# A change to a kernel

A Trainium2 kernel in raw Bass. Each change is traced through the code before it is run; then its result is given, and at the end why.

## The inputs

From the reference program:

~~~python
kernel_name = 'mk_early_fusion_embed_d1_tok_img256_r4_a2ace6'
~~~

The reference program's inputs, by name, type and shape:

~~~text
x: float32 [8, 64, 64, 64]
x_txt: int32 [8, 128]
L0_tok_Wq: float32 [64, 64]
L0_tok_bq: float32 [64]
L0_tok_Wk: float32 [64, 64]
L0_tok_bk: float32 [64]
L0_tok_Wv: float32 [64, 64]
L0_tok_bv: float32 [64]
L0_tok_Wo: float32 [64, 64]
L0_tok_bo: float32 [64]
L0_txt_shared_embedding: float32 [12504, 64]
L0_txt_hash_weights_table: float32 [25000, 2]
L0_attn_Wf: float32 [64, 512]
L0_attn_Uf: float32 [128, 512]
L0_attn_bf: float32 [512]
L0_attn_Wb: float32 [64, 512]
L0_attn_Ub: float32 [128, 512]
L0_attn_bb: float32 [512]
L0_attn_Wd: float32 [256, 512]
L0_attn_Ud: float32 [128, 512]
L0_attn_bd: float32 [512]
L0_attn_Wo: float32 [128, 64]
L0_attn_bo: float32 [64]
L0_ffn_attention_mask: float32 [8, 1, 1, 1024]
L0_ffn_wr: float32 [64, 1]
L0_ffn_br: float32 [1]
L0_ffn_w1: float32 [64, 256]
L0_ffn_b1: float32 [256]
L0_ffn_w2: float32 [256, 64]
L0_ffn_b2: float32 [64]
~~~

## The kernel

This version passes the check below. Parts that the changes do not touch are left out, as marked.

~~~python
from contextlib import ExitStack
import concourse.bass as bass
from concourse import mybir
F32 = mybir.dt.float32
F16 = mybir.dt.float16
BF16 = mybir.dt.bfloat16
I32 = mybir.dt.int32
ALU = mybir.AluOpType
ACT = mybir.ActivationFunctionType
AX = mybir.AxisListType
B, D, W = 8, 64, 64
GS, NH = 8, 8
T_IMG, T_TXT = (W // GS) ** 2, 128
T = T_IMG + T_TXT
# ... lines 15 to 18 left out
TOK = T * B
CH_T = 16
CC = CH_T * B
CHUNKS = T // CH_T
TXT_CHUNKS = T_TXT // CH_T
IMG_CHUNKS = T_IMG // CH_T
HALF = T // 2
KEEP = max(1, int(0.5 * T)) - 1
# ... lines 27 to 32 left out
H_SCALE = 2.0 ** 15
U_SCALE = 2.0 ** 4
X_SCALE = 2.0 ** 12
W_SCALE = H_SCALE * U_SCALE / X_SCALE
SEED_SCALE = 2.0 ** 5
SEED_IDENT = H_SCALE * U_SCALE / SEED_SCALE
Z_ACT = 0.5 / (H_SCALE * U_SCALE)
NEG = -30000.0
ROOT_MAGIC = float(0x5f3759df)
GELU_C, GELU_S = 0.044715, 0.7978845608028654
# ... lines 43 to 65 left out
EARLY = 2
BLOCKS = PAIRS * 4
def build(nc, xg, xt, ids, table, hashw, packa, packb, packc, biasx, maskc, out):
    with ExitStack() as ctx:
        def sb(name, shape, dt=F32):
            return ctx.enter_context(nc.sbuf_tensor(name, shape, dt))
# ... lines 72 to 79 left out
        mk = sb("mk", [2, 640], F16)
# ... lines 81 to 125 left out
        irt, iru, i_three = [sb(n, [128, 1]) for n in ("irt", "iru", "i_three")]
        ett, etu, e_three = [sb(n, [128, TXT_CHUNKS // 2]) for n in ("ett", "etu", "e_three")]
        XK = sb("XK", [128, TOK], F16)
        XC = sb("XC", [128, TOK], F16)
        WK = sb("WK", [128, 2 * 512], F16)
        WC = sb("WC", [128, 2 * 512], F16)
        ident16 = sb("ident16", [128, 128], F16)
        Ua = sb("Ua", [128, 3 * 512], F16)
        Ul = sb("Ul", [128, 3 * 512], F16)
        Wda = sb("Wda", [128, 2 * 512], F16)
        Wdl = sb("Wdl", [128, 2 * 512], F16)
        G = [sb(f"G{d}", [128, 2, 5, B]) for d in range(2)]
        prod = [sb(f"prod{d}", [128, 2, B]) for d in range(2)]
        osc = [sb(f"osc{d}", [128, B]) for d in range(2)]
# ... lines 140 to 145 stand in the diff
        sq = sb("sq", [D, CC])
        cen = sb("cen", [D, CC])
        var, var_nh, rstd, rt, ru, three_half = [sb(n, [128, 1]) for n in ("var", "var_nh", "rstd", "rt", "ru", "three_half")]
        xn = sb("xn", [65, CC])
# ... lines 150 to 156 stand in the diff
        parts = sb("parts", [128, CC])
        ab = sb("ab", [128, CHUNKS * 128])
        wcol = sb("wcol", [HALF, 2 * B])
        beats = [[sb(f"beats{j}{i}", [HALF, HALF * B], BF16) for i in range(2)] for j in range(2)]
        equal = [sb(f"equal{j}", [HALF, HALF * B], BF16) for j in range(2)]
        tie = [sb(f"tie{j}", [HALF, HALF * B], BF16) for j in range(2)]
        ones16 = sb("ones16", [HALF, 2], BF16)
        keep = sb("keep", [128, CHUNKS])
        fin = sb("fin", [128, CHUNKS, D])
        zA, zB, p_small, p_a, p_b, p_x0, p_x1, p_t = [psum(n) for n in (
            "zA", "zB", "p_small", "p_a", "p_b", "p_x0", "p_x1", "p_t")]
        p_x = [p_x0, p_x1]
        s_ca, s_cu, s_ce, s_cd, s_cl, s_cb, s_cc, s_bias, s_mask, s_ids = [sem("s_" + n) for n in (
            "ca", "cu", "ce", "cd", "cl", "cb", "cc", "bias", "mask", "ids")]
        s_xg = [sem(f"s_xg{i}") for i in range(BUFS)]
        s_xt = [sem(f"s_xt{i}") for i in range(BUFS)]
        L = {n: [sem(f"s_{n}{d}") for d in range(2)] for n in (
            "zgfi zo gates ogate prod cell osc tanhc ha hfull hb".split())}
        S = {n: sem("s_" + n) for n in (
            "consts qsum q_mm qm k_mm qk score_mm negmax exp rsum pt_mm pt y_mm yrow yt_mm ys_up ys_down o_mm h1 "
            "m2_mm m2 btok ident16 wk wc ua ul bias_hi bias_lo "
# ... lines 178 to 184 stand in the diff
        AHEAD = STRIPS - 2
        STEADY = range(-3, AHEAD)
        UP, DOWN = slice(0, D), slice(D, 128)
        def after(queue, semaphore, count):
            if count > 0:
                queue.wait_ge(semaphore, count)
        def g_block(ap, n):
            return ap.rearrange("p (n c) -> p n c", n=n)[:, :, 0:128]
        def fio_blocks(ap, n):
            return ap.rearrange("p (n c) -> p n c", n=n)[:, :, 128:512]
        def strip_queries(n):
            return qsum[:, n * 32:n * 32 + 32]
        def txt_cols(tile, rows, j):
            return tile[rows, T_IMG * B + j * 512:T_IMG * B + j * 512 + 512]
        p_cen = p_x1
        ROOTS = slice(TXT_CHUNKS // 2, TXT_CHUNKS + EARLY)
        LATE = range(EARLY, IMG_CHUNKS)
        BESIDE_CHUNKS = 4
        CENTRE_AT = {EARLY: (19, 20), EARLY + 1: (53, 54)}
        SPREAD_AT = {EARLY: (34, 35), EARLY + 1: (67, 68)}
        def decoder_weights(n):
            net, g, half = n // 8, n % 8 // 2, n % 2
            c = slice(g * 128 + half * 64, g * 128 + half * 64 + 64)
            src = A(("Ud", "Wd0", "Wd1")[net])[:, c]
            at = (2 * 512 if net == 0 else (net - 1) * 512) + c.start
            high, low = (Ua, Ul) if net == 0 else (Wda, Wdl)
            return src, high[:, at:at + 64], low[:, at:at + 64], (2.0 if g == 0 else 1.0) * U_SCALE
# ... lines 212 to 219 stand in the diff
            return wcol[:, 8 * j:8 * j + 8].rearrange("p (o b) -> p o b", o=1).broadcast_to([HALF, n, B])
        def tb(ap):
            return ap[:, :].rearrange("p (t b) -> p t b", b=B)
        def earlier(lo, hi):
            return A("before", HALF)[:, lo:hi].rearrange("p (t o) -> p t o", o=1).broadcast_to([HALF, hi - lo, B])
        STORE_CHUNKS = 3
        BEATS = 7
        def store(queue, c):
            k0, k1 = STORE_CHUNKS * c, STORE_CHUNKS * (c + 1)
            queue.wait_ge(S["fin"], k1)
            queue.dma_start(out[k0 * CC:k1 * CC, :].rearrange("(k p) d -> p k d", p=128),
                            fin[:, k0:k1, :]).then_inc(S["out"], 16)
        @block.sync
# ... lines 233 to 268 left out
        def _(pool):
# ... lines 270 to 299 left out
            for k in range(2):
                c = slice(k * B, k * B + B)
                h_(pool.tensor_tensor(hx[:, c], hp[:, c], idf[:, :], ALU.subtract))
                h_(pool.tensor_tensor(hx[:, c], hx[:, c], small[:, :], ALU.mult))
            h_(pool.tensor_tensor(hp[:, :], hp[:, :], hx[:, :], ALU.subtract))
# ... lines 305 to 307 left out
            def gathers(k0, k1, landed):
                for k in reversed(range(k0, k1)):
                    for h in range(2):
                        pool.indirect_dma_start(
                            out=emb[:, h, k, :], out_offset=None, in_=table,
                            in_offset=bass.IndirectOffsetOnAxis(ap=hidx[:, h * B + k:h * B + k + 1], axis=0)
                        ).then_inc(landed, 16)
                    pool.indirect_dma_start(
                        out=hwt[:, k, :], out_offset=None, in_=hashw,
                        in_offset=bass.IndirectOffsetOnAxis(ap=widx[:, k:k + 1], axis=0)
# ... lines 318 to 326 left out
            def text_centred(n, j):
# ... lines 328 to 331 left out
                pool.tensor_tensor(txtn[:, c, :], txt[:, c, :],
                                   tmean[:, c].rearrange("p (b o) -> p b o", o=1).broadcast_to([128, half, D]),
                                   ALU.subtract).then_inc(S["tcen"], 1)
# ... lines 335 to 337 left out
            for d in range(2):
                pool.memset(G[d][:, :, 0:4, :], 0.0).then_inc(L["gates"][d], 1)
                pool.memset(G[d][:, :, 4, :], 0.0).then_inc(L["ogate"][d], 1)
                pool.memset(ha[d][:, :], 0.0).then_inc(L["ha"][d], 1)
                pool.memset(hb[d][:, :], 0.0).then_inc(L["hb"][d], 1)
# ... lines 343 to 366 left out
            pool.tensor_scalar(A("Wo"), A("Wo"), 1.0 / H_SCALE, None, ALU.mult).then_inc(S["small_w"], 1)
# ... lines 368 to 402 left out
            pool.wait_ge(S["equal"], 3)
            pool.tensor_tensor(tb(tie[1]), tb(equal[1]), earlier(0, HALF), ALU.mult).then_inc(S["pool_beats"], 1)
        @block.tensor
        def _(pe):
            def mm(o, l, r, start=True, stop=True):
                return pe.matmul(o, l, r, start=start, stop=stop, skip_group_check=True)
            def query(n):
                pe.wait_ge(S["qsum"], n + 1)
                after(pe, S["qm"], n)
                mm(p_small[:, 0:32], A("wq"), strip_queries(n)).then_inc(S["q_mm"], 1)
            def query_key(n):
                pe.wait_ge(S["qm"], n + 1)
                after(pe, S["qk"], n)
                mm(p_a[:, :], A("wk"), qm[:, :]).then_inc(S["k_mm"], 1)
            def scores(n):
                pe.wait_ge(S["qk"], n + 1)
                after(pe, S["exp"], n)
                mm(p_b[:, :], mk[:, 0:128], mk[:, 128:640], stop=False)
                for j in range(4):
                    for p in range(PAIRS):
                        r = j * PAIRS + p
                        last = mm(p_b[32 * p:32 * p + 32, j * 128:j * 128 + 128], qk[:, 32 * r:32 * r + 32],
# ... lines 425 to 432 left out
            def pixel_sums(n):
# ... lines 434 to 436 left out
                for j in range(4):
                    for p in range(PAIRS):
                        r = j * PAIRS + p
                        last = mm(zA[32 * p:32 * p + 32, j * 128:j * 128 + 128],
# ... lines 441 to 449 left out
            def attn_out(n):
                after(pe, S["h1"], n)
                for e in range(2):
                    mm(zB[0:D, 32 * e:32 * e + 32], A(f"res{e}"), strip_queries(n), start=(e == 0), stop=False)
# ... lines 454 to 457 left out
                for q in range(4):
                    last = mm(zB[0:D, 0:64], M2[:, q * 64:q * 64 + 64], ysb[:, q * 64:q * 64 + 64], start=False)
                last.then_inc(S["o_mm"], 1)
            def last_probs_out(j):
                if j == 0:
                    pe.wait_ge(S["exp"], STRIPS)
                ins = pe.transpose(p_b[:, j * 128:j * 128 + 128], prob[:, j * 128:j * 128 + 128], A("ident"))
                if j == 3:
                    ins.then_inc(S["pt_mm"], 1)
            def last_pixel_sums(j, h):
# ... lines 468 to 471 left out
                for p in range(PAIRS):
                    r = (j * PAIRS + p) * 128 + 64 * h
                    ins = mm(p_b[32 * p:32 * p + 32, j * 128 + 64 * h:j * 128 + 64 * h + 64],
# ... lines 475 to 489 left out
            def late_attn_out(n, k, o):
# ... lines 491 to 496 left out
                if k < 2:
                    mm(o[0:D, 32 * k:32 * k + 32], A(f"res{k}"), strip_queries(n), start=(k == 0), stop=False)
# ... lines 499 to 503 left out
                ins = mm(o[0:D, 0:64], M2[:, q * 64:q * 64 + 64], ysb[:, q * 64:q * 64 + 64], start=False)
                if q == 3:
                    ins.then_inc(S["o_mm"], 1)
            def value_out_weights():
                pe.wait_ge(s_cc, 16)
                for half in range(2):
                    mm(p_x1[half * D:half * D + D, 0:256], Cc("wv"), Cc("woh")[:, half * 256:half * 256 + 256], start=True)
                mm(p_x1[0:D, 256:257], Cc("wo"), Cc("bv"), start=False).then_inc(S["m2_mm"], 1)
            def centre(c0, c1, o):
                mm(o[:, c0 * CC:c1 * CC], Bc("center"), h1T[:, c0 * CC:c1 * CC]).then_inc(S["cen"], 1)
            def variances(c0, c1, o):
                for k in range(c0, c1):
                    last = mm(o[:, k:k + 1], sqT[:, k * CC:k * CC + CC], Bc("mean")[:, 0:1])
                last.then_inc(S["var"], 1)
            def spread_roots(c0, c1, col, o):
                for k in range(c0, c1):
                    last = mm(o[:, k * CC:k * CC + CC], col[:, k - c0:k - c0 + 1].broadcast_to([128, 128]), A("ident"))
                last.then_inc(S["bc_mm"], 1)
            def text_raw(j, m):
# ... lines 523 to 528 left out
                ins = pe.transpose(p_b[0:D, m * 128:m * 128 + 128], txt[:, 4 * j + m, :], A("ident"))
# ... lines 530 to 534 left out
            def keep_clock(n):
                for _ in range(n):
                    mm(p_x0[:, 0:128], A("ident"), A("ident"))
# ... lines 538 to 578 left out
            def beside(hs):
# ... lines 580 to 589 left out
                elif hs in (43, 44):
                    late_attn_out(STRIPS - 1, hs - 43, p_b)
                elif hs in range(47, 51):
                    late_attn_out(STRIPS - 1, hs - 45, p_b)
# ... lines 594 to 606 left out
                for c in LATE:
                    q = c - EARLY
                    if hs in CENTRE_AT[c]:
# ... lines 610 to 616 left out
                        ins = mm(p_t[:, h * 64:h * 64 + 64], Bc("center"), h1T[:, c * CC + h * 64:c * CC + h * 64 + 64])
                        if h == 1:
                            ins.then_inc(S["cen"], 1)
                    elif hs == CENTRE_AT[c][1] + 3:
                        pe.wait_ge(S["sq"], 2 + q)
                        mm(p_t[:, CC:CC + 1], sqT[:, c * CC:c * CC + CC], Bc("mean")[:, 0:1]).then_inc(S["var"], 1)
                    elif hs in SPREAD_AT[c]:
# ... lines 624 to 626 left out
                        ins = mm(p_t[:, 256 + h * 64:320 + h * 64], rcol[:, c:c + 1].broadcast_to([128, 128]),
# ... lines 628 to 636 left out
            def U(part, net, g):
                return part[:, net * 512 + g * 128:net * 512 + g * 128 + 128]
            def z(g, d, par):
                c = par * B if g == 3 else (par * 3 + g) * B
                return (o_bank if g == 3 else z_bank)[d][:, c:c + B]
            def z_pair(g, d):
                bank = o_bank[d][:, 0:2 * B] if g == 3 else z_bank[d][:, 0:6 * B]
# ... lines 644 to 646 left out
            def seed(rows, t):
                pe.wait_ge(L["gates"][0], t + 1)
                for part in range(2):
                    mm(zA[:, 0:24], ident16[:, :], rows(part)[:, 0:24], start=(part == 0))
                pe.wait_ge(L["ogate"][0], t + 1)
                for part in range(2):
                    mm(zB[:, 0:B], ident16[:, :], rows(part)[:, 24:32], start=(part == 0))
            def inputs(d, t, first=False):
                token = t if d == 0 else -t + (T - 2)
                cols = bass.ds(token * B, 2 * B)
                pe.wait_ge(L["gates"][d], t + 1)
                for g in range(4):
                    if g == 3:
                        pe.wait_ge(L["ogate"][d], t + 1)
                    w = slice(d * 512 + g * 128, d * 512 + g * 128 + 128)
                    xk, xc = [x[:, cols].rearrange("p (s b) -> p s b", s=2) for x in (XK, XC)]
                    mm(z_pair(g, d), WK[:, w], xk, start=(g in (0, 3)))
                    last = mm(z_pair(g, d), WC[:, w], xc, start=False)
                    if first and g == 2:
# ... lines 666 to 684 stand in the diff
                    t = c * CH_T + u
                    begin = extra is not None and t == 0
                    if not begin:
                        recur(0, 0, t, u % 2)
                    if u % 2 == 0:
                        inputs(1, t, begin)
                    if extra is not None:
                        extra(2 * CH_T * c + 2 * u)
                    if not begin:
                        recur(1, 1, t, u % 2)
                    if u % 2 == 1 and (ahead or u < CH_T - 1):
                        inputs(0, c * CH_T + (u + 1))
                    if extra is not None:
                        extra(2 * CH_T * c + 2 * u + 1)
# ... lines 699 to 716 left out
            for d in range(2):
                pe.wait_ge(L["ha"][d], T + 1)
                pe.wait_ge(L["hb"][d], T + 1)
            pe.wait_ge(S["ud_hi"], WEIGHT_PIECES)
            pe.wait_ge(S["ud_lo"], WEIGHT_PIECES)
            pe.wait_ge(S["tt_copy"], 2)
            pe.wait_ge(S["small_w"], 5)
            pe.wait_ge(S["ident16"], 1)
            for g in range(4):
                for d in range(2):
                    c = slice(d * 512 + g * 128, d * 512 + g * 128 + 128)
                    for part, state in ((Wda, ha), (Wdl, ha), (Wda, hb)):
                        last = mm(p_t[:, 8 * g:8 * g + 8], part[:, c], state[d][:, :],
                                  start=(g == 0 and d == 0 and part is Wda and state is ha))
            last.then_inc(S["lat"], 1)
# ... lines 732 to 759 stand in the diff
            def dec_body(k, behind, extra={}):
                for u in range(CH_T):
                    seed(lambda part: zcs[part][:, :], k * CH_T + (T + u))
                    if behind:
# ... lines 764 to 770 stand in the diff
                for b in range(B):
                    last = pe.transpose(p_t[0:HALF, 256 + 8 * hf + b:256 + 8 * hf + b + 1], rivals[:, hf, :, b],
                                        A("ident", 1)[:, 0:1])
                last.then_inc(S["wc_mm"], 1)
            dec_body(0, False)
            with pe.Fori(1, CHUNKS - 1) as k:
# ... lines 777 to 783 stand in the diff
            pe.wait_ge(S["ab"], CHUNKS)
            pe.wait_ge(S["beats"], BEATS)
            pe.wait_ge(S["pool_beats"], 1)
            for k in range(CHUNKS):
                ih, c = k // (CHUNKS // 2), (k % (CHUNKS // 2)) * CC
                for m, part in enumerate((beats[0][ih], beats[1][ih], tie[ih])):
                    last = mm(p_small[:, k:k + 1], part[:, c:c + CC], ones16[:, 0:1], start=(k == 0 and m == 0))
            last.then_inc(S["rank"], 1)
        @block.scalar
        def _(act):
            def query_key(n):
                act.wait_ge(S["k_mm"], n + 1)
                after(act, S["score_mm"], n)
                act.copy(qk[:, :], p_a[:, :]).then_inc(S["qk"], 1)
            def exps(n):
# ... lines 799 to 801 left out
                for j in range(4):
                    c = j * 128
                    last = act.activation(prob[:, c:c + 128], p_b[:, c:c + 128], ACT.Exp, bias=negmax[:, j:j + 1],
                                          accum_out=esum[:, n % 2, j:j + 1])
                last.then_inc(S["exp"], 1)
            def probs(n):
                act.wait_ge(S["pt_mm"], n + 1)
                after(act, S["y_mm"], n)
                act.copy(probT[:, :], p_t[:, :]).then_inc(S["pt"], 1)
            def sums(n):
# ... lines 812 to 814 left out
                for j in range(4):
                    last = act.activation(yrow[:, j * 128:j * 128 + 128], zA[:, j * 128:j * 128 + 128], ACT.Copy,
                                          scale=rsum[:, n % 2, j:j + 1])
                last.then_inc(S["yrow"], 1)
            def sums_up(n):
                act.wait_ge(S["yt_mm"], n + 1)
                after(act, S["o_mm"], n)
                for half in range(2):
                    last = act.copy(ysb[half * D:half * D + D, :].rearrange("c (q e n) -> c e q n", q=4, e=2)[:, 0, :, :],
                                    p_x0[UP, :].rearrange("c (n m) -> c m n", m=16)[:, 4 * half:4 * half + 4, :])
                last.then_inc(S["ys_up"], 1)
            def scaled(dst, src, n, scale, done):
                act.activation(g_block(dst, n), g_block(src, n), ACT.Copy, scale=2.0 * scale).then_inc(done, 1)
                act.activation(fio_blocks(dst, n), fio_blocks(src, n), ACT.Copy, scale=scale).then_inc(done, 1)
            def squares(q, c0, c1, o):
                act.wait_ge(S["cen"], q)
                act.activation(sqT[:, c0 * CC:c1 * CC], o[0:D, c0 * CC:c1 * CC], ACT.Square).then_inc(S["sq"], 1)
            def roots(q, c0, c1, o):
                act.wait_ge(S["bc_mm"], q)
                act.copy(spread[:, c0 * CC:c1 * CC], o[:, c0 * CC:c1 * CC]).then_inc(S["spread"], 1)
            def image_high(q, c0, c1):
                act.wait_ge(S["xs"], q)
                act.copy(XK[:, c0 * CC:c1 * CC], xs[:, c0 * CC:c1 * CC]).then_inc(S["xk_img"], 1)
            def sums_part(n, k):
# ... lines 839 to 843 left out
                ins = act.copy(ysb[half * D:half * D + D, :].rearrange("c (q e n) -> c e q n", q=4, e=2)[:, e, :, :],
# ... lines 845 to 849 left out
            def last_exps(j):
# ... lines 851 to 855 left out
                ins = act.activation(prob[:, c:c + 128], p_b[:, c:c + 128], ACT.Exp, bias=negmax[:, j:j + 1],
# ... lines 857 to 859 left out
            def last_probs(j):
# ... lines 861 to 863 left out
                ins = act.copy(probT[:, j * 128:j * 128 + 128], p_b[:, j * 128:j * 128 + 128])
                if j == 3:
                    ins.then_inc(S["pt"], 1)
            def last_sums(j):
# ... lines 868 to 872 left out
                ins = act.activation(yrow[:, j * 128:j * 128 + 128], p_b[:, j * 128:j * 128 + 128], ACT.Copy,
                                     scale=rsum[:, n % 2, j:j + 1])
                if j == 3:
                    ins.then_inc(S["yrow"], 1)
            def decoder_high(n):
                if n == 0:
                    act.wait_ge(s_cd, 16)
                src, high, _, scale = decoder_weights(n)
                act.activation(high, src, ACT.Copy, scale=scale).then_inc(S["ud_hi"], 1)
            act.wait_ge(s_ca, 16)
            act.activation(ident16[:, :], A("ident"), ACT.Copy, scale=SEED_IDENT).then_inc(S["ident16"], 1)
            act.wait_ge(s_bias, 32)
            scaled(WC[DOWN, :], bw[DOWN, :], 2, W_SCALE, S["bias_hi"])
            for i in STEADY:
# ... lines 887 to 892 left out
                if i == -1:
                    act.wait_ge(S["m2_mm"], 1)
                    act.copy(M2[:, :], p_x1[:, 0:256]).then_inc(S["m2"], 1)
# ... lines 896 to 903 left out
                if i == AHEAD - 4:
                    act.wait_ge(s_cu, 16)
                    scaled(Ua[:, 0:1024], ca[:, PA["Uf"][0]:PA["Ub"][1]], 2, U_SCALE, S["ua"])
# ... lines 907 to 911 left out
            act.activation(txt_cols(XK, slice(0, 128), 1), p_t[:, :], ACT.Copy, scale=X_SCALE).then_inc(S["xk_txt"], 1)
# ... lines 913 to 915 left out
            def beside(hs):
# ... lines 917 to 920 left out
                elif hs in range(16, 20):
# ... lines 922 to 924 left out
                    act.activation(txt_sq[:, k, :], txt[:, k, :], ACT.Square, bias=tmean[:, k:k + 1],
# ... lines 926 to 930 left out
                elif hs in range(61, 65):
# ... lines 932 to 934 left out
                    ins = act.activation(txt_cols(XK, slice(0, 128), 0)[:, m * CC:m * CC + CC], p_x1[:, m * CC:m * CC + CC],
                                         ACT.Copy, scale=X_SCALE)
                    if m == 3:
                        ins.then_inc(S["xk_txt"], 1)
                elif hs in (66, 67, 68, 70):
# ... lines 940 to 942 left out
                    ins = act.copy(txt_cols(h1T, UP, 1)[:, m * CC:m * CC + CC], p_b[0:D, m * CC:m * CC + CC])
                    if m == 3:
                        ins.then_inc(S["tt_copy"], 1)
                elif hs in range(78, 82):
# ... lines 947 to 949 left out
                    ins = act.copy(txt_cols(h1T, UP, 0)[:, m * CC:m * CC + CC], p_b[0:D, m * CC:m * CC + CC])
# ... lines 951 to 954 left out
                for c in LATE:
                    q = c - EARLY
                    if hs == CENTRE_AT[c][1] + (0 if q == 0 else 1):
                        act.wait_ge(S["cen"], 2 + q)
                        act.activation(sqT[:, c * CC:c * CC + CC], p_t[0:D, 0:CC], ACT.Square).then_inc(S["sq"], 1)
                    elif hs == SPREAD_AT[c][1] + 1:
                        act.wait_ge(S["bc_mm"], 2 + q)
                        act.copy(spread[:, c * CC:c * CC + CC], p_t[:, 256:256 + CC]).then_inc(S["spread"], 1)
                    elif hs in range(SPREAD_AT[c][1] + 4, SPREAD_AT[c][1] + 6):
                        h = hs - SPREAD_AT[c][1] - 4
                        if h == 0:
                            act.wait_ge(S["xs"], 2 + q)
                        at = c * CC + h * 64
# ... lines 968 to 982 stand in the diff
                        step(d, c * CH_T + u, u % 2, u % 2)
                        if extra is not None:
                            extra(2 * CH_T * c + 2 * u + d)
            for c in range(BESIDE_CHUNKS):
                enc_body(c, beside)
# ... lines 988 to 1018 stand in the diff
        @block.vector
        def _(v):
            def group_sums(n):
                v.wait_ge(s_xg[n % BUFS], 16 * (n // BUFS + 1))
                for g in range(2):
                    last = v.tensor_reduce(
                        strip_queries(n).rearrange("q (r g) -> q r g", g=2)[:, :, g],
                        X[:, n % BUFS, :].rearrange("q (r w h) -> q r w h", r=BLOCKS, h=16)[:, :, :, GS * g:GS * g + GS],
                        AX.XY, ALU.add)
                last.then_inc(S["qsum"], 1)
            def query(n):
                v.wait_ge(S["q_mm"], n + 1)
                after(v, S["k_mm"], n)
# ... lines 1032 to 1035 left out
            def maxima(n):
                v.wait_ge(S["score_mm"], n + 1)
                after(v, S["exp"], n)
                v.tensor_reduce(negmax[:, :], p_b[:, :].rearrange("p (j m) -> p j m", j=4), AX.X, ALU.max,
# ... lines 1040 to 1129 left out
            def image_low(q, c):
                if c.start % CC == 0:
                    v.wait_ge(S["xk_img"], q)
                return v.tensor_tensor(XK[DOWN, c], xs[DOWN, c], XK[DOWN, c], ALU.subtract)
            def text_low(k, h0, h1, o):
                at, m = (IMG_CHUNKS + k) * CC, k % 4 * CC
                if h0 == 0:
                    v.wait_ge(S["xk_txt"], 1 if k >= 4 else 2)
                v.scalar_tensor_tensor(XK[DOWN, at + h0:at + h1], o[DOWN, m + h0:m + h1], X_SCALE, XK[DOWN, at + h0:at + h1],
                                       ALU.mult, ALU.subtract)
# ... lines 1140 to 1148 left out
            def decoder_low(n):
                v.wait_ge(S["ud_hi"], n + 1)
                src, high, low, scale = decoder_weights(n)
                v.scalar_tensor_tensor(low, src, scale, high, ALU.mult, ALU.subtract).then_inc(S["ud_lo"], 1)
            def lows(dst, src, high, n, scale, done):
                v.scalar_tensor_tensor(g_block(dst, n), g_block(src, n), 2.0 * scale, g_block(high, n), ALU.mult,
                                       ALU.subtract).then_inc(done, 1)
                v.scalar_tensor_tensor(fio_blocks(dst, n), fio_blocks(src, n), scale, fio_blocks(high, n), ALU.mult,
                                       ALU.subtract).then_inc(done, 1)
# ... lines 1158 to 1161 left out
            for i in STEADY:
# ... lines 1163 to 1170 left out
                if i == AHEAD - 3:
                    v.wait_ge(S["ua"], 2)
                    lows(Ul[:, 0:1024], ca[:, PA["Uf"][0]:PA["Ub"][1]], Ua[:, 0:1024], 2, U_SCALE, S["ul"])
# ... lines 1174 to 1206 left out
            def beside(hs):
# ... lines 1208 to 1238 left out
                elif hs in (50, 51):
                    tokens_part(STRIPS - 1, hs - 50, p_b)
# ... lines 1241 to 1244 left out
                for c in LATE:
                    q, var_at, at = c - EARLY, CENTRE_AT[c][1] + 3, SPREAD_AT[c][1]
                    if hs in range(var_at, var_at + 4):
                        late_root(c, hs - var_at)
                    elif hs in (at + 2, at + 3):
                        h = hs - at - 2
                        ins = normalised(2 + q, slice(c * CC + 64 * h, c * CC + 64 * h + 64), p_t[:, 64 * h:64 * h + 64])
                        if h == 1:
                            ins.then_inc(S["xs"], 1)
                    elif hs == at + 4:
                        image_ones(2 + q, c)
                    elif hs in (at + 6, at + 7):
                        h = hs - at - 6
                        ins = image_low(2 + q, slice(c * CC + 64 * h, c * CC + 64 * h + 64))
                        if h == 1:
                            ins.then_inc(S["x_img"], 1)
            def products(d, t, par):
                v.wait_ge(L["gates"][d], t + 2)
                v.scalar_tensor_tensor(prod[d][:, :, :], G[d][:, par, 2:4, :], 1.0, G[d][:, par, 0:2, :], ALU.add,
                                       ALU.mult).then_inc(L["prod"][d], 1)
            def cell(d, t, par):
# ... lines 1266 to 1274 stand in the diff
                v.wait_ge(L["osc"][d], t + 1)
                v.tensor_tensor(ha[d][:, :], osc[d][:, :], tc[d], ALU.mult).then_inc(L["ha"][d], 1)
                v.tensor_tensor(h_out, osc[d][:, :], tc[d], ALU.mult).then_inc(L["hfull"][d], 1)
# ... lines 1278 to 1283 stand in the diff
                    state_high(0, t, H[0][:, :])
                    products(1, t, par)
                    state_low(0, t, H[0][:, :])
                    cell(1, t, par)
                    scaled_o(1, t, par)
                    if extra is not None:
                        extra(2 * CH_T * c + 2 * u)
                    state_high(1, t, H[1][:, :])
                    if ahead or u < CH_T - 1:
                        products(0, c * CH_T + (u + 1), 1 - par)
                    state_low(1, t, H[1][:, :])
                    if ahead or u < CH_T - 1:
                        cell(0, c * CH_T + (u + 1), 1 - par)
                        scaled_o(0, c * CH_T + (u + 1), 1 - par)
                    if extra is not None:
                        extra(2 * CH_T * c + 2 * u + 1)
            products(0, 0, 0)
            cell(0, 0, 0)
            scaled_o(0, 0, 0)
            for c in range(BESIDE_CHUNKS):
                enc_body(c, True, beside)
            with v.Fori(BESIDE_CHUNKS, CHUNKS - 1) as c:
                enc_body(c, True)
            enc_body(CHUNKS - 1, False)
            v.wait_ge(S["lat"], 1)
            v.scalar_tensor_tensor(zc[:, :].rearrange("p (g b) -> p g b", g=4), p_t[:, 0:32].rearrange("p (g b) -> p g b", g=4),
                                   SEED_SCALE / (H_SCALE * U_SCALE),
# ... lines 1311 to 1319 stand in the diff
            def mlp(u, k):
                if u == 0:
# ... lines 1322 to 1328 stand in the diff
                    v.wait_ge(S["varp"], 2 * k + 1)
                    v.tensor_scalar(ru[:, :].bitcast(I32), var[:, :].bitcast(I32), 1, None,
                                    ALU.logical_shift_right).then_inc(S["varp"], 1)
# ... lines 1332 to 1354 stand in the diff
                                           wrow[D:128, bass.ds(k * CC, CC)], ALU.add, ALU.mult).then_inc(S["bt"], 1)
            def dec_body(k, behind, extra=None):
# ... lines 1357 to 1366 stand in the diff
                        v.tensor_copy(hist[:, 0:B], H[0][:, :]).then_inc(S["first_h"], 1)
                    if extra is not None:
                        extra(u)
            def rival_columns(hf):
                v.wait_ge(S["wc_mm"], hf + 1)
                v.tensor_copy(wcol[:, 8 * hf:8 * hf + 8], p_t[0:HALF, 256 + 8 * hf:256 + 8 * hf + 8]).then_inc(S["wcol"], 1)
            def compare(dst, i, j, op, lo=0, hi=HALF):
                return v.tensor_tensor(tb(dst)[:, lo:hi, :], own(i)[:, lo:hi, :],
                                       rival(j, hi - lo), op)
            def ties(j, lo=0, hi=HALF):
                return v.tensor_tensor(tb(tie[j])[:, lo:hi, :], tb(equal[j])[:, lo:hi, :], earlier(lo, hi), ALU.mult)
            def first_half_ranks(u):
                mid = HALF // 2
                if u == 4:
                    rival_columns(0)
                elif u == 5:
                    v.wait_ge(S["wcol"], 1)
                    compare(equal[0], 0, 0, ALU.is_equal, 0, mid).then_inc(S["equal"], 1)
                elif u == 10:
                    compare(equal[0], 0, 0, ALU.is_equal, mid, HALF).then_inc(S["equal"], 1)
                elif u in (12, 13):
                    h = u - 12
                    compare(beats[0][0], 0, 0, ALU.is_lt, mid * h, mid * (h + 1)).then_inc(S["beats"], 1)
                elif u in (14, 15):
                    h = u - 14
                    v.wait_ge(S["equal"], 2)
                    ties(0, mid * h, mid * (h + 1)).then_inc(S["beats"], 1)
            dec_body(0, False)
            with v.Fori(1, CHUNKS - 1) as k:
                dec_body(k, True)
# ... lines 1397 to 1403 stand in the diff
            compare(beats[0][1], 1, 0, ALU.is_le).then_inc(S["beats"], 1)
            compare(beats[1][1], 1, 1, ALU.is_lt).then_inc(S["beats"], 1)
            compare(beats[1][0], 0, 1, ALU.is_lt).then_inc(S["beats"], 1)
            v.wait_ge(S["rank"], 1)
            v.tensor_scalar(keep[:, :], p_small[:, 0:CHUNKS], KEEP - 0.5, None, ALU.is_lt).then_inc(S["keep"], 1)
            v.wait_ge(S["keep"], 1)
            abv = ab[:, :].rearrange("p (k s d) -> p k s d", k=CHUNKS, s=2)
            for k in range(CHUNKS):
                v.scalar_tensor_tensor(fin[:, k, :], abv[:, k, 1, :], keep[:, k:k + 1], abv[:, k, 0, :], ALU.mult,
                                       ALU.add).then_inc(S["fin"], 1)
def kernel(**inputs):
    import numpy as np
    import concourse.bacc as bacc
# ... lines 1417 to 1438 left out
    put("wq", diagonal(inp["L0_tok_Wq"].T))
# ... lines 1440 to 1443 left out
    wo = np.asarray(inp["L0_tok_Wo"].T, f)
# ... lines 1445 to 1462 left out
    for n in "fbd":
        put("U" + n, gates(inp["L0_attn_U" + n]))
# ... lines 1465 to 1467 left out
    put("bd", gates(inp["L0_attn_bd"][None]).reshape(4, HID).T)
# ... lines 1469 to 1482 left out
    arrays = {
        "xg": np.ascontiguousarray(x.transpose(3, 1, 2, 5, 0, 4, 6)).reshape(STRIPS, 128, BLOCKS * 128),
        "xt": np.ascontiguousarray(x.transpose(3, 4, 6, 5, 0, 1, 2)).reshape(STRIPS, 128, BLOCKS * 128),
        "ids": np.ascontiguousarray(inp["x_txt"].T.reshape(TXT_CHUNKS, CC).T),
# ... lines 1487 to 1495 left out
    got = r.results[0]["out"].reshape(T, B, D)
    return np.ascontiguousarray(got.transpose(1, 0, 2))
~~~

## The check

Each version is built for the chip and then run in the instruction-level simulator with its race detector on. The run must end, and the outputs must be finite and agree with the reference within bounds. A version can fail by a data race, a semaphore race, a deadlock, NaN or inf, wrong values, a read of memory that it has not written, or a refusal by the build. The simulator fills memory that was never written with NaN and refuses most reads of bytes that still belong to an earlier tile.

## Change 1, to the kernel above

~~~diff
--- before.py
+++ after.py
@@ -140,6 +140,8 @@
         H = [sb(f"H{d}", [128, B]) for d in range(2)]
         ha = [sb(f"ha{d}", [128, B], F16) for d in range(2)]
         hb = [sb(f"hb{d}", [128, B], F16) for d in range(2)]
+        dec_sub = sb("dec_sub", [128, 3 * B], F16)
+        dec_out = sb("dec_out", [128, 3 * B], F16)
         zc = sb("zc", [128, 32])
         zcs = [sb(f"zcs{p}", [128, 32], F16) for p in range(2)]
         hist = sb("hist", [128, CC])
@@ -150,7 +152,6 @@
         h2 = sb("h2", [D, CC])
         wrow = sb("wrow", [128, TOK])
         usq = sb("usq", [128, 256])
-        uin = sb("uin", [128, 256])
         uin2 = sb("uin2", [128, 256])
         uth = sb("uth", [128, 256])
         ug = sb("ug", [128, 256])
@@ -178,7 +179,7 @@
             "cen sq var root bc_mm xs xk_img x_img xk_txt x_txt hash hidx gath_late gath_early txt tt_mm tt_copy small_w memset "
             "tmul tsum tmean tcen tsq tssq tvar tnewton txtn tn_mm spread first_h ud_hi ud_lo lat zc zcs "
             "iseed inewton eseed enewton esq f_mm h2 fcen fsq cenc fvar varp vseed newton fbc xn "
-            "r_mm wrow u_mm usq uin uin2 uth ug y2_mm bt at ab_mm ab wc_mm wcol equal beats pool_beats rank keep fin out"
+            "r_mm wrow u_mm usq uin2 uth ug y2_mm bt at ab_mm ab wc_mm wcol equal beats pool_beats rank keep fin out"
         ).split()}
         block = ctx.enter_context(nc.Block())
         TEXT_NEWTON = 12
@@ -212,8 +213,13 @@
         WEIGHT_PIECES = 24
         HIGH_AT, LOW_AT = 84, 90
         tc = [p_x0[:, B * (1 + d):B * (2 + d)] for d in range(2)]
+        dec_mul = p_x[0][:, 2 * B:5 * B]
         z_bank = (zA, p_a)
         o_bank = (zB, p_small)
+        def third(ap, k):
+            return ap.rearrange("p (b k) -> p b k", k=3)[:, :, k]
+        dec_o, dec_tc = third(dec_mul, 1), third(dec_mul, 2)
+        dec_ha, dec_hb = third(dec_sub[:, :], 2), third(dec_out[:, :], 2)
         def own(i):
             return wrow[0:HALF, i * HALF * B:(i + 1) * HALF * B].rearrange("p (t b) -> p t b", b=B)
         def rival(j, n):
@@ -666,19 +672,21 @@
                         last.then_inc(L["zgfi"][d], 1)
                     elif first and g == 3:
                         last.then_inc(L["zo"][d], 1)
-            def recur(d, net, t, par):
+            def recur(d, net, t, par, h_high=None, h_low=None):
                 def high(g):
                     for part in (Ua, Ul):
-                        mm(z(g, d, par), U(part, net, g), ha[d][:, :], start=False)
+                        mm(z(g, d, par), U(part, net, g), ha[d][:, :] if h_high is None else h_high, start=False)
                 def low(g):
-                    return mm(z(g, d, par), U(Ua, net, g), hb[d][:, :], start=False)
+                    return mm(z(g, d, par), U(Ua, net, g), hb[d][:, :] if h_low is None else h_low, start=False)
                 pe.wait_ge(L["ha"][d], t + 1)
-                for g in range(4):
+                for g in range(4 if h_high is None else 3):
                     high(g)
                 pe.wait_ge(L["hb"][d], t + 1)
                 for g in range(3):
                     last = low(g)
                 last.then_inc(L["zgfi"][d], 1)
+                if h_high is not None:
+                    high(3)
                 low(3).then_inc(L["zo"][d], 1)
             def enc_body(c, ahead, extra=None):
                 for u in range(CH_T):
@@ -732,28 +740,29 @@
             pe.wait_ge(S["zcs"], 2)
             def mlp(u, k):
                 if u == 1:
+                    pe.wait_ge(L["hfull"][0], CH_T * k + (T + CH_T))
                     mm(p_t[0:D, 0:CC], A("Wo"), hist[:, :]).then_inc(S["f_mm"], 1)
                 elif u == 2:
                     pe.wait_ge(S["h2"], k + 1)
                     mm(p_small[:, 0:CC], Bc("center"), h2[:, :]).then_inc(S["fcen"], 1)
-                elif u == 3:
+                elif u == 4:
                     pe.wait_ge(S["fsq"], k + 1)
                     mm(p_a[:, 0:1], sq[:, :], Bc("mean")[:, 0:1]).then_inc(S["fvar"], 1)
-                elif u == 6:
+                elif u == 7:
                     pe.wait_ge(S["newton"], 12 * k + 12)
                     mm(p_a[:, CC:2 * CC], rstd[:, :].broadcast_to([128, 128]), A("ident")).then_inc(S["fbc"], 1)
-                elif u in (7, 8):
-                    h = u - 7
+                elif u in (8, 9):
+                    h = u - 8
                     pe.wait_ge(S["xn"], k + 1)
                     mm(p_b[:, h * 128:h * 128 + 128], Bc("w1", 65)[:, h * 128:h * 128 + 128], xn[:, :]).then_inc(S["u_mm"], 1)
-                elif u == 9:
+                elif u == 10:
                     mm(p_a[:, 256:256 + CC], Bc("wr", 65), xn[:, :]).then_inc(S["r_mm"], 1)
-                elif u == 11:
+                elif u == 13:
                     pe.wait_ge(S["ug"], k + 1)
                     mm(p_x1[:, 0:CC], A("w2a"), ug[:, 0:128], stop=False)
-                elif u == 12:
+                elif u == 14:
                     mm(p_x1[:, 0:CC], A("w2b"), ug[:, 128:256], start=False).then_inc(S["y2_mm"], 1)
-                elif u == 13:
+                elif u == CH_T:
                     pe.wait_ge(S["bt"], k + 1)
                     pe.wait_ge(S["at"], k + 1)
                     pe.transpose(p_x1[:, CC:2 * CC], parts[:, :], A("ident")).then_inc(S["ab_mm"], 1)
@@ -764,7 +773,9 @@
                         mlp(u, k - 1)
                     if u in extra:
                         extra[u]()
-                    recur(0, 2, k * CH_T + (T + u), 0)
+                    recur(0, 2, k * CH_T + (T + u), 0, dec_ha, dec_hb)
+                if behind:
+                    mlp(CH_T, k - 1)
             rivals = wrow[0:1, :].rearrange("p (h t b) -> p h t b", h=2, b=B)
             def rival_weights(hf):
                 pe.wait_ge(S["wrow"], CHUNKS // 2 * (hf + 1))
@@ -777,7 +788,7 @@
                 dec_body(k, True)
             dec_body(CHUNKS - 1, True, {4: lambda: rival_weights(0)})
             pe.wait_ge(L["hb"][0], 2 * T + 1)
-            for u in range(CH_T):
+            for u in range(CH_T + 1):
                 mlp(u, CHUNKS - 1)
                 if u == 10:
                     rival_weights(1)
@@ -968,15 +979,17 @@
                         ins = act.copy(XK[:, at:at + 64], xs[:, at:at + 64])
                         if h == 1:
                             ins.then_inc(S["xk_img"], 1)
-            def step(d, t, par, zp):
+            def step(d, t, par, zp, out=None):
                 act.wait_ge(L["zgfi"][d], t + 1)
                 act.activation(G[d][:, par, 1:4, :], z_bank[d][:, zp * 3 * B:(zp + 1) * 3 * B].rearrange("p (g b) -> p g b", g=3),
                                ACT.Tanh, scale=Z_ACT).then_inc(L["gates"][d], 1)
                 act.wait_ge(L["zo"][d], t + 1)
-                act.activation(G[d][:, par, 4, :], o_bank[d][:, zp * B:(zp + 1) * B], ACT.Tanh,
+                if out is not None:
+                    act.wait_ge(L["hfull"][d], t)
+                act.activation(G[d][:, par, 4, :] if out is None else dec_o, o_bank[d][:, zp * B:(zp + 1) * B], ACT.Tanh,
                                scale=Z_ACT).then_inc(L["ogate"][d], 1)
                 act.wait_ge(L["cell"][d], t + 1)
-                act.activation(tc[d], G[d][:, 1 - par, 0, :], ACT.Tanh, scale=0.5).then_inc(L["tanhc"][d], 1)
+                act.activation(tc[d] if out is None else out, G[d][:, 1 - par, 0, :], ACT.Tanh, scale=0.5).then_inc(L["tanhc"][d], 1)
             def enc_body(c, extra=None):
                 for u in range(CH_T):
                     for d in range(2):
@@ -988,31 +1001,31 @@
             with act.Fori(BESIDE_CHUNKS, CHUNKS) as c:
                 enc_body(c)
             def mlp(u, k):
-                if u == 1:
+                if u == 2:
                     act.wait_ge(S["fcen"], k + 1)
                     act.activation(sq[:, :], p_small[0:D, 0:CC], ACT.Square).then_inc(S["fsq"], 1)
                     act.copy(cen[:, :], p_small[0:D, 0:CC]).then_inc(S["cenc"], 1)
-                elif u == 7:
+                elif u == 9:
                     act.wait_ge(S["u_mm"], 2 * k + 2)
-                    act.activation(usq[:, :], p_b[:, 0:256], ACT.Square).then_inc(S["usq"], 1)
-                elif u == 8:
-                    act.wait_ge(S["r_mm"], k + 1)
-                    act.copy(wrow[:, bass.ds(k * CC, CC)], p_a[:, 256:256 + CC]).then_inc(S["wrow"], 1)
-                elif u == 9:
+                    act.activation(usq[:, :], p_b[:, 0:256], ACT.Square, scale=GELU_C ** 0.5).then_inc(S["usq"], 1)
+                elif u == 11:
                     act.wait_ge(S["uin2"], k + 1)
                     act.activation(uth[:, :], uin2[:, :], ACT.Tanh, scale=GELU_S).then_inc(S["uth"], 1)
                 elif u == 12:
+                    act.wait_ge(S["r_mm"], k + 1)
+                    act.copy(wrow[:, bass.ds(k * CC, CC)], p_a[:, 256:256 + CC]).then_inc(S["wrow"], 1)
+                elif u == 15:
                     act.wait_ge(S["ab_mm"], k + 1)
                     act.copy(ab[:, bass.ds(k * 128, 128)], p_x1[:, CC:2 * CC]).then_inc(S["ab"], 1)
             def dec_body(k, behind):
                 for u in range(CH_T):
-                    step(0, k * CH_T + (T + u), u % 2, 0)
+                    step(0, k * CH_T + (T + u), u % 2, 0, dec_tc)
                     if behind:
                         mlp(u, k - 1)
             dec_body(0, False)
             with act.Fori(1, CHUNKS) as k:
                 dec_body(k, True)
-            for u in range(CH_T):
+            for u in (2, 9, 12, 11, 15):
                 mlp(u, CHUNKS - 1)
             store(act, 1)
             store(act, 3)
@@ -1266,9 +1279,9 @@
                 v.wait_ge(L["prod"][d], t + 1)
                 v.scalar_tensor_tensor(G[d][:, 1 - par, 0, :], prod[d][:, 0, :], 0.5, prod[d][:, 1, :], ALU.mult,
                                        ALU.add).then_inc(L["cell"][d], 1)
-            def scaled_o(d, t, par):
+            def scaled_o(d, t, par, o=None):
                 v.wait_ge(L["ogate"][d], t + 2)
-                v.tensor_scalar(osc[d][:, :], G[d][:, par, 4, :], 1.0, 0.5 * H_SCALE, ALU.add,
+                v.tensor_scalar(osc[d][:, :], G[d][:, par, 4, :] if o is None else o, 1.0, 0.5 * H_SCALE, ALU.add,
                                 ALU.mult).then_inc(L["osc"][d], 1)
             def state_high(d, t, h_out):
                 v.wait_ge(L["tanhc"][d], t + 1)
@@ -1278,6 +1291,14 @@
             def state_low(d, t, h_out):
                 v.wait_ge(L["hfull"][d], t + 1)
                 v.tensor_tensor(hb[d][:, :], h_out, ha[d][:, :], ALU.subtract).then_inc(L["hb"][d], 1)
+            def decoder_state(t):
+                v.wait_ge(L["tanhc"][0], t + 1)
+                v.wait_ge(L["osc"][0], t + 1)
+                v.tensor_tensor(dec_ha, osc[0][:, :], dec_tc, ALU.mult).then_inc(L["ha"][0], 1)
+                v.wait_ge(L["ha"][0], t + 2)
+                v.tensor_tensor_scan(dec_out[:, :], dec_mul, dec_sub[:, :], 0.0, ALU.mult, ALU.subtract).then_inc(L["hb"][0], 1)
+            def decoder_full(h_out):
+                v.tensor_tensor(h_out, osc[0][:, :], dec_tc, ALU.mult).then_inc(L["hfull"][0], 1)
             def enc_body(c, ahead, extra=None):
                 for u in range(CH_T):
                     t, par = c * CH_T + u, u % 2
@@ -1311,9 +1332,12 @@
                                    A("bd").rearrange("p (g o) -> p g o", o=1).broadcast_to([128, 4, B]), ALU.mult,
                                    ALU.add).then_inc(S["zc"], 1)
             v.memset(G[0][:, 0, 0, :], 0.0).then_inc(S["zc"], 1)
-            v.memset(ha[0][:, :], 0.0).then_inc(S["zc"], 1)
-            v.memset(hb[0][:, :], 0.0).then_inc(S["zc"], 1)
-            v.wait_ge(S["zc"], 4)
+            v.memset(dec_ha, 0.0).then_inc(S["zc"], 1)
+            v.memset(dec_out[:, :], 0.0).then_inc(S["zc"], 1)
+            v.memset(third(dec_sub[:, :], 0), -0.5 * H_SCALE).then_inc(S["zc"], 1)
+            v.memset(third(dec_sub[:, :], 1), -0.5 * H_SCALE).then_inc(S["zc"], 1)
+            v.memset(dec_mul, 0.0).then_inc(S["zc"], 1)
+            v.wait_ge(S["zc"], 7)
             v.tensor_copy(zcs[0][:, :], zc[:, :]).then_inc(S["zcs"], 1)
             v.wait_ge(S["zcs"], 1)
             v.tensor_tensor(zcs[1][:, :], zc[:, :], zcs[0][:, :], ALU.subtract).then_inc(S["zcs"], 1)
@@ -1322,7 +1346,7 @@
                     v.wait_ge(S["f_mm"], k + 1)
                     v.scalar_tensor_tensor(h2[:, :], p_t[0:D, 0:CC], Bc("boA"), h1T[:, bass.ds(k * CC, CC)], ALU.add,
                                            ALU.add).then_inc(S["h2"], 1)
-                elif u == 2:
+                elif u == 3:
                     v.wait_ge(S["fvar"], k + 1)
                     v.tensor_scalar(var[:, :], p_a[:, 0:1], EPS, None, ALU.add).then_inc(S["varp"], 1)
                     v.tensor_scalar(var_nh[:, :], p_a[:, 0:1], EPS, -0.5, ALU.add, ALU.mult)
@@ -1332,23 +1356,20 @@
                     v.wait_ge(S["varp"], 2 * k + 2)
                     v.tensor_scalar(rstd[:, :].bitcast(I32), ru[:, :].bitcast(I32), -1.0, ROOT_MAGIC, ALU.mult,
                                     ALU.add).then_inc(S["vseed"], 1)
-                elif u == 5:
+                elif u == 6:
                     v.wait_ge(S["fbc"], k + 1)
                     v.wait_ge(S["cenc"], k + 1)
                     v.tensor_tensor(xn[0:D, :], p_a[0:D, CC:2 * CC], cen[:, :], ALU.mult).then_inc(S["xn"], 1)
-                elif u == 6:
+                elif u == 7:
                     v.wait_ge(S["xn"], k + 1)
                     v.tensor_tensor(parts[0:D, :], h2[:, :], xn[0:D, :], ALU.add).then_inc(S["at"], 1)
-                elif u == 7:
+                elif u == 10:
                     v.wait_ge(S["usq"], k + 1)
-                    v.tensor_scalar(uin[:, :], usq[:, :], GELU_C, 1.0, ALU.mult, ALU.add).then_inc(S["uin"], 1)
-                elif u == 8:
-                    v.wait_ge(S["uin"], k + 1)
-                    v.tensor_tensor(uin2[:, :], uin[:, :], p_b[:, 0:256], ALU.mult).then_inc(S["uin2"], 1)
-                elif u == 9:
+                    v.scalar_tensor_tensor(uin2[:, :], usq[:, :], 1.0, p_b[:, 0:256], ALU.add, ALU.mult).then_inc(S["uin2"], 1)
+                elif u == 11:
                     v.wait_ge(S["uth"], k + 1)
                     v.scalar_tensor_tensor(ug[:, :], uth[:, :], 1.0, p_b[:, 0:256], ALU.add, ALU.mult).then_inc(S["ug"], 1)
-                elif u == 11:
+                elif u == 14:
                     v.wait_ge(S["y2_mm"], k + 1)
                     v.wait_ge(S["wrow"], k + 1)
                     v.scalar_tensor_tensor(parts[D:128, :], p_x1[D:128, 0:CC], A("b2")[D:128, :],
@@ -1357,10 +1378,10 @@
                 for u in range(CH_T):
                     t, h_out = k * CH_T + (T + u), H[0][:, :] if u == 0 else hist[:, u * B:u * B + B]
                     products(0, t, u % 2)
+                    scaled_o(0, t, u % 2, dec_o)
                     cell(0, t, u % 2)
-                    scaled_o(0, t, u % 2)
-                    state_high(0, t, h_out)
-                    state_low(0, t, h_out)
+                    decoder_state(t)
+                    decoder_full(h_out)
                     if behind:
                         mlp(u, k - 1)
                     if u == 1:
@@ -1397,7 +1418,7 @@
             dec_body(CHUNKS - 1, True, first_half_ranks)
             for u in range(CH_T):
                 mlp(u, CHUNKS - 1)
-                if u == 9:
+                if u == 11:
                     rival_columns(1)
                     v.wait_ge(S["wcol"], 2)
                     compare(equal[1], 1, 1, ALU.is_equal).then_inc(S["equal"], 1)
~~~

### Trace

1. The hunks in order.
- Buffers: adds `dec_sub` and `dec_out` ([128,24] fp16). Drops `uin` and its semaphore.
- Names: `dec_mul` = p_x0 columns 16:40, split in threes into `dec_o` (slot 1) and `dec_tc` (slot 2). `dec_ha` is slot 2 of `dec_sub`, `dec_hb` slot 2 of `dec_out`.
- PE `recur`: optional state operands, with gate 3 moved after the zgfi increment.
- PE `mlp`: later slots, an hfull wait at u=1, the transpose at u=16 after the loop, and a 17-trip tail.
- ACT `step`: writes `dec_o` and `dec_tc` to PSUM, with an added hfull wait. ACT `mlp` slots move, Square is scaled, tail order is (2, 9, 12, 11, 15).
- Vector: `scaled_o` source, `decoder_state` with a scan, `decoder_full`, memsets with zc 7, `mlp` slots, `scaled_o` before `cell`, rank columns at tail u=11.

2. Scan arithmetic. State is mul*state - sub, starting at 0. Slot 0: 0*s + 16384 = 16384. Slot 1: o*16384 + 16384, which is 0.5*H_SCALE*(1+o), the value of osc. Slot 2: tc*osc - ha, the low part. The next batch element starts with multiplier 0, so nothing leaks while the state is finite. In fp16, -16384 is exact and slot 1 is at most 32768, below the fp16 maximum. The Trainium skill's VectorE page gives fp32 internal compute, so the residual is formed before the fp16 rounding. The values are right.

3. Are all scan operands written first? `dec_mul` is memset to 0 and slots 1 and 2 come from ACT. `dec_sub` slots 0 and 1 are memset, slot 2 is `dec_ha`. zc counts 1 (zc) + 1 (G) + 5 memsets = 7, matching `v.wait_ge(S["zc"], 7)`. Then zcs reaches 2, PE waits for it, and zgfi/zo lead to ACT. So ACT's first `dec_o` write follows the memset. Columns 16:24 were tc[1] of the encoder, last read by vector's own earlier instructions. No printed line places a PE write to p_x0 between `lat` and the decoder.

4. Legality. The scan has one PSUM input (`dec_mul`) and one SBUF input. `decoder_state` and `decoder_full` take osc from SBUF and `dec_tc` from PSUM; `uin2` takes usq and p_b. Each has one PSUM tensor. ACT writes to PSUM are presumably fp32, since the tc writes to p_x0 already were; the `psum` helper is left out. The fp16 stride-3 operands start on even bytes. The Trainium skill does not say whether the builder objects to a scan with an fp16 output; a small doubt stays.

5. First decoder step, t=T=192. PE waits ha>=193 and hb>=193, reached by the encoder's memset plus 192 steps. It reads the zeroed `dec_ha`/`dec_hb`, ordered by zcs. ACT waits `hfull >= 192`; the encoder made exactly 192 increments. Vector: products (gates>=194), `scaled_o` (ogate>=194), cell, then tanhc>=193, ha to 194, wait ha>=194, scan hb to 194, hfull to 193. Step 193: PE waits ha and hb >=194, ACT waits hfull>=193. Last, t=383: hfull reaches 384 and hb 385, matching `pe.wait_ge(L["hb"][0], 2 * T + 1)`.

6. Can ACT and vector meet in bank p_x0? ACT's `dec_o` write at t waits for hfull>=t, after vector's last p_x0 read of step t-1. Vector then reads `dec_o` after ogate. ACT's `dec_tc` write waits for cell>=t+1, and `scaled_o` now stands before `cell` in vector's FIFO, so that read is behind the cell increment. Vector's later p_x0 reads wait for tanhc. The two engines alternate; the `hfull` wait and the new order of `scaled_o` and `cell` are what separate them.

7. Does `high(3)` after zgfi race? It writes zB while ACT reads zA. ACT's zB read waits for zo, on `low(3)`. The next zB seed waits for ogate, the next zA seed for gates. `dec_ha` is rewritten only after tanhc(t), which follows ACT's zo wait, so `high(3)` has read it. The same holds for `dec_out`.

8. Same-engine hazards. osc is awaited in `decoder_state`, and `dec_ha` by the ha wait. The wait in `state_low` that covered H[0] is gone: is the copy to hist at u=1 still ordered? H[0] at u=0 raises hfull, ACT's ogate at u=1 waits for it, and vector's `scaled_o` at u=1 waits for ogate. That chain orders the copy.

9. hist. PE at u=1 of body k calls mlp(1,k-1) and waits hfull >= 16(k-1)+208 = 16k+192, all of chunk k-1. Body 1: 208; tail: 16*11+208 = 384, the total. Overwrite of hist[:,8:16] at u=1: f_mm is issued before recur(1), PE matmuls complete in order, and vector's write follows that recur through ACT. The copy to column block 0 comes later still. Closed both ways.

10. Slots inside a body; PE runs mlp(u) before recur(u), the others after their step.
- Vector u=0 waits f_mm (PE u=1). PE's seed(1) needs only gates and ogate of step 0, already issued. h2 then releases fcen (PE u=2), ACT u=2, fvar (PE u=4), vector u=3.
- PE u=4 needs only gate outputs of step 3, so vector waiting at u=3 is no cycle. vseed leads to the newton count; those lines are left out, but the count 12k+12 is unchanged.
- PE u=7 fbc, vector u=6 xn, u=7 at. PE u=8,9 give u_mm, ACT u=9 usq, vector u=10 uin2, ACT u=11 uth, vector u=11 ug, PE u=13,14, vector u=14 (also wrow from ACT u=12), PE 16, ACT u=15. Every wait points to work reachable earlier.

11. Banks here. p_b: PE writes until u_mm, ACT reads until usq, vector reads at 10 and 11; the next PE write is a chunk later. p_a: fbc, vector xn, PE waits xn before r_mm at 10, ACT reads at 12; fvar comes next chunk. p_x1: y2, vector reads and raises bt, PE transposes after bt, ACT reads after ab_mm; its next PE write is u=13 of the next body. `parts[0:D]` is rewritten at vector u=7, after recur(0), which PE issues behind the transpose.

12. GELU: Square with scale sqrt(C) gives C*u*u; (that + 1)*u equals the former uin2.

13. Tail. PE u=10 issues r_mm, then rival_weights(1) waits wrow>=12. ACT runs 12 before 11, so wrow is delivered without waiting on uin2. Would the order 11 first hang? Not relevant; vector reaches u=10 from usq anyway. Vector u=11 takes uth, then wc_mm>=2, already issued by PE. Its ug, issued before the wc_mm wait, leads to y2, bt, the transpose at u=16, and ACT 15. The tail ends. In body 11, rival_weights(0) at u=4 needs wrow>=6 and has 10; its p_t write follows the h2 read, since PE waited on h2 at u=2.

14. Weighing. No count, bank or lifetime failed. The riskiest access is ACT's `dec_tc` write beside vector's read of `dec_o`, closed by `act.wait_ge(L["cell"][d], t + 1)` with `scaled_o` issued before `cell`. What remains is the builder's view of the scan and its fp16 output. The forecast is a pass.

Verdict before the run: it passes the check (chance of passing: 86 in 100).

### Result

The version passed the check. It also gave the right result on a Trainium2 chip.

## Why change 1 passed

A near version failed with a data race:

~~~text
PsumBankConflict: PSUM bank conflict (core 0): Activation WRITE(p_x0) and the earlier DVE READ(p_x0) both use PSUM bank 5, partitions 0-31, and nothing orders them: the earlier instruction is DVE instruction #2489 and engine Activation is only synchronized with DVE instructions through #2488.
Prior Instruction I-10315 : DVE TensorScalarPtr wait:S[s_ogate0]>=194 out=[dt.float32@osc0_set:[[8, 128], [1, 8]]] in=[dt.float32@p_x0_set+17:[[512, 128], [3, 8]], 1, 16384] op0=AluOpType.add reverse0=False op1=AluOpType.mult reverse1=False apply_transpose=False is_tensor_scalar_addr=False is_scalar_tensor_tensor=False is_tensor_tensor_scan=False negate_second_output=False  update:S[s_osc0]++1
[cut]
~~~

From that version to this one:

~~~diff
--- before.py
+++ after.py
@@ -985,4 +985,6 @@
                                ACT.Tanh, scale=Z_ACT).then_inc(L["gates"][d], 1)
                 act.wait_ge(L["zo"][d], t + 1)
+                if out is not None:
+                    act.wait_ge(L["hfull"][d], t)
                 act.activation(G[d][:, par, 4, :] if out is None else dec_o, o_bank[d][:, zp * B:(zp + 1) * B], ACT.Tanh,
                                scale=Z_ACT).then_inc(L["ogate"][d], 1)
@@ -1377,6 +1379,6 @@
                     t, h_out = k * CH_T + (T + u), H[0][:, :] if u == 0 else hist[:, u * B:u * B + B]
                     products(0, t, u % 2)
+                    scaled_o(0, t, u % 2, dec_o)
                     cell(0, t, u % 2)
-                    scaled_o(0, t, u % 2, dec_o)
                     decoder_state(t)
                     decoder_full(h_out)
~~~

The weakest place is PSUM bank `p_x0`. It now holds both `dec_o` and `dec_tc`: ScalarE writes them and VectorE reads them.

In `step`, ScalarE writes `dec_tc` after `act.wait_ge(L["cell"][d], t + 1)`. That wait covers the read of `dec_o` only because `scaled_o(0, t, u % 2, dec_o)` stands before `cell(0, t, u % 2)` on the vector queue.

The near version had them the other way round. Its message shows this pair at t=192: the read at `p_x0_set+17` with `s_ogate0>=194` is DVE #2489, while Activation is synchronized only through #2488, likely the cell instruction. The blamed write is likely the `dec_tc` tanh.

The other differing line, `act.wait_ge(L["hfull"][d], t)`, orders the next `dec_o` write behind the `dec_tc` read in `decoder_full`. Without it, `zo` reaches back only to the scan, through `hb`. That race is read from the code, since the message names another pair; removing that line alone is not run.

The rule is the Trainium skill's PSUM page: two engines may not touch one bank and quadrant together, different columns included. Before the change `osc` read `G` in SBUF, so `scaled_o` did not touch the bank.

The trace in hindsight. Step 6 decided it: it names both orderings that the near version lacked, the `hfull` wait and `scaled_o` ahead of `cell`. The recount agrees: zc 7, hfull 208 for body 1 and 384 at the end, hb 385, wrow 10 at the first `rival_weights`. Step 3 rested partly on unseen calls (`keep_clock` writes `p_x0`, its calls are left out), step 4 on the left-out `psum` helper, and step 10 on the left-out newton lines. The pass settles step 4's doubt over the scan with fp16 output, and the chip run gave the right result too.

To carry over. When an operand moves from SBUF into a PSUM bank shared by ScalarE and VectorE, check for each access that its wait reaches a compute instruction at or after the other engine's last access to that bank and quadrant, whichever columns are touched.
